# A change to a kernel

A Trainium2 kernel in raw Bass. Each change is traced through the code before it is run; then its result is given, and at the end why.

## The inputs

From the reference program:

~~~python
kernel_name = 'mk_rec_standalone_d1_rec_r8_21c91a'
~~~

The reference program's inputs, by name, type and shape:

~~~text
r_dense: float32 [512, 13]
r_sparse_idx: int32 [512, 26]
L0_rec_emb_tables: float32 [26, 12500, 64]
L0_rec_dw1: float32 [13, 64]
L0_rec_db1: float32 [64]
L0_rec_dw2: float32 [64, 64]
L0_rec_db2: float32 [64]
L0_rec_ow1: float32 [2079, 512]
L0_rec_ob1: float32 [512]
L0_rec_ow2: float32 [512, 256]
L0_rec_ob2: float32 [256]
L0_rec_ow3: float32 [256, 128]
L0_rec_ob3: float32 [128]
L0_rec_ow4: float32 [128, 1]
L0_rec_ob4: float32 [1]
~~~

## The kernel

This version passes the check below.

~~~python
from contextlib import ExitStack
import concourse.bass as bass
from concourse import mybir
B = 512
NF = 26
V = 12500
D = 64
ND = 13
NE = NF + 1
H1, H2, H3 = 512, 256, 128
P = 128
TILES = B // P
LAST = TILES - 1
FIELD_CHUNKS = NF // 2
QUAD = 32
GROUPS = [(0, 4), (4, 8), (8, 12), (12, 13)]
NG = len(GROUPS)
SLOTS = 7
QUAD_SLOTS = [6, 6, 7, 7]
PLACES = 4 * SLOTS
DENSE_PLACE = SLOTS - 1
IDLE_PLACE = 2 * SLOTS - 1
EVEN_PLACE = 2 * SLOTS
ODD_PLACES = [0, 1, 2, 3, 7, 8, 9, 10, 4, 5, 11, 12, 27]
ONES_ROW = PLACES
CHUNKS = FIELD_CHUNKS + SLOTS
W_GROUP = 4
W_GROUPS = CHUNKS // W_GROUP
BANK_FROM = [0, 72, P]
EARLY = LAST * P
Z1_STEPS = [(0, 1), (1, 2), (2, 4)]
STEPS = len(Z1_STEPS)
K1 = H1 // P
LAYER2_STEPS = [[(0, 0)], [(0, 1), (1, 0), (1, 1)], [(0, 2), (0, 3), (1, 2), (1, 3)]]
DENSE_X, DENSE_W1, DENSE_W2, DENSE_B1, DENSE_B2 = 0, B, B + D, B + 2 * D, B + 2 * D + 1
DENSE_COLS = B + 2 * D + 2
IDENT, OW2, OW3 = 0, P, P + 4 * H2
OW4 = OW3 + 2 * H3
OB2, OB3, OB4 = OW4 + 1, OW4 + 3, OW4 + 4
SMALL_COLS = OW4 + 5
F32 = mybir.dt.float32
I32 = mybir.dt.int32
ACT = mybir.ActivationFunctionType
ALU = mybir.AluOpType
def place(field):
    return EVEN_PLACE + field // 2 if field % 2 == 0 else ODD_PLACES[field // 2]
def build(nc, idx, tables, dense_pack, small_pack, w1, out):
    with ExitStack() as ctx:
        def sb(name, shape, dt=F32):
            return ctx.enter_context(nc.sbuf_tensor(name, shape, dt))
        def ps(name, shape):
            return ctx.enter_context(nc.psum_tensor(name, shape, F32))
        def sem(name):
            return ctx.enter_context(nc.semaphore(name))
        idx_raw = sb("idx_raw", [P, TILES, NF], I32)
        idx_wrap = sb("idx_wrap", [P, TILES, NF], I32)
        idx_pos = sb("idx_pos", [P, TILES, NF], I32)
        table_base = sb("table_base", [P, TILES, NF], I32)
        rows = sb("rows", [P, TILES, NF], I32)
        gathered = sb("gathered", [P, NF, D])
        dense_sb = sb("dense_sb", [D, DENSE_COLS])
        small = sb("small", [P, SMALL_COLS])
        dense_h = sb("dense_h", [D, B])
        dense_emb = sb("dense_emb", [D, B])
        w = sb("w", [P, CHUNKS, H1])
        emb = sb("emb", [P, P, PLACES])
        pairs = sb("pairs", [P, SLOTS, P])
        z1 = sb("z1", [P, H1])
        z1t = sb("z1t", [P, K1, B])
        z2t = sb("z2t", [P, H2 // P, B])
        z3t = sb("z3t", [P, B])
        y = sb("y", [1, B])
        ident = small[:, IDENT:IDENT + P]
        ow2 = small[:, OW2:OW2 + 4 * H2].rearrange("p (k n) -> p k n", k=4)
        ow3 = small[:, OW3:OW3 + 2 * H3].rearrange("p (k n) -> p k n", k=2)
        ow4 = small[:, OW4:OW4 + 1]
        turned = [ps(f"turned{i}", [P, 512]) for i in range(2)]
        acc = ps("acc", [P, H1])
        inter = [ps(f"inter{i}", [P, 512]) for i in range(2)]
        bank_a, bank_b, bank_c = (ps(f"bank_{x}", [P, 512]) for x in "abc")
        dense_mm1, dense_mm2 = bank_a[0:D, :], bank_b[0:D, :]
        idx_in = sem("idx_in")
        later_idx_in = sem("later_idx_in")
        base_made = sem("base_made")
        idx_step = sem("idx_step")
        rows_ready = sem("rows_ready")
        rows_done = sem("rows_done")
        dense_in = sem("dense_in")
        small_in = sem("small_in")
        w_in = [sem(f"w_in{i}") for i in range(W_GROUPS)]
        dense_mm = sem("dense_mm")
        dense_act = sem("dense_act")
        ones_set = sem("ones_set")
        group_in = [sem(f"group_in{g}") for g in range(NG)]
        group_turned = sem("group_turned")
        kept_act = sem("kept_act")
        kept_dve = sem("kept_dve")
        dense_placed = sem("dense_placed")
        inter_done = sem("inter_done")
        moved_act = sem("moved_act")
        moved_dve = sem("moved_dve")
        acc_done = sem("acc_done")
        z1_done = sem("z1_done")
        z1_turn = sem("z1_turn")
        z1t_done = sem("z1t_done")
        z2_mm = sem("z2_mm")
        z2_act = sem("z2_act")
        z2_dve = sem("z2_dve")
        z3_mm = sem("z3_mm")
        z3_act = sem("z3_act")
        y_mm = sem("y_mm")
        y_done = sem("y_done")
        y_out = sem("y_out")
        block = ctx.enter_context(nc.Block())
        def evens(g):
            c0, c1 = GROUPS[g]
            return emb[:, :, EVEN_PLACE + c0:EVEN_PLACE + c1].rearrange("p b c -> p c b")
        def odds(g):
            c0, c1 = GROUPS[g]
            if g == 2:
                return emb[0:D, :, 0:2 * SLOTS].rearrange("p b (h s) -> p h s b", s=SLOTS)[:, :, 4:6, :]
            first = ODD_PLACES[c0]
            return emb[0:D, :, first:first + c1 - c0].rearrange("p b c -> p c b")
        def turned_odds(g):
            c0, c1 = GROUPS[g]
            bank = turned[g % 2][D:P, 0:(c1 - c0) * P]
            if g == 2:
                return bank.rearrange("p (h s b) -> p h s b", h=2, s=2)
            return bank.rearrange("p (c b) -> p c b", b=P)
        def turned_all(g):
            c0, c1 = GROUPS[g]
            return turned[g % 2][:, 0:(c1 - c0) * P].rearrange("p (c b) -> p c b", b=P)
        def move(copy, k, quads):
            b0, b1 = BANK_FROM[k:k + 2]
            for j in quads:
                for q in range(4):
                    top = QUAD_SLOTS[q]
                    src = inter[k][QUAD * j:QUAD * j + PLACES, 0:(b1 - b0) // 4 * PLACES] \
                        .rearrange("p (n g) -> p n g", g=PLACES)[:, :, SLOTS * q:SLOTS * q + top]
                    dst = pairs[QUAD * q:QUAD * q + PLACES, 0:top, b0:b1] \
                        .rearrange("p s (n j) -> p n s j", j=4)[:, :, :, j]
                    last = copy(dst, src)
            return last
        @block.sync
        def _(sp):
            sp.dma_start(idx_raw[:, 0:1, :], idx[:, 0:1, :]).then_inc(idx_in, 16)
            sp.dma_start(idx_raw[:, 1:TILES, :], idx[:, 1:TILES, :]).then_inc(later_idx_in, 16)
            for g in range(W_GROUPS):
                groups = slice(g * W_GROUP, (g + 1) * W_GROUP)
                sp.dma_start(w[:, groups, :], w1[:, groups, :]).then_inc(w_in[g], 16)
            sp.wait_ge(y_done, 2)
            sp.dma_start(out, y[:]).then_inc(y_out, 16)
            sp.wait_ge(y_out, 16)
        @block.gpsimd
        def _(pool):
            nc.gpsimd.iota(table_base[:], pattern=[[0, TILES], [V, NF]], base=0,
                           channel_multiplier=0).then_inc(base_made, 1)
            pool.wait_ge(rows_ready, 1)
            for t in range(TILES):
                if t == 1:
                    pool.wait_ge(rows_done, 1)
                if t:
                    pool.wait_ge(inter_done, 2 * t)
                for g, (c0, c1) in enumerate(GROUPS):
                    for s in range(2 * c0, 2 * c1):
                        pool.indirect_dma_start(
                            out=gathered[:, s, :], out_offset=None, in_=tables,
                            in_offset=bass.IndirectOffsetOnAxis(ap=rows[:, t, s:s + 1], axis=0),
                        ).then_inc(group_in[g], 16)
        @block.tensor
        def _(pe):
            pe.wait_ge(dense_in, 16)
            nc.tensor.matmul(dense_mm1, dense_sb[0:ND, DENSE_W1:DENSE_W1 + D],
                             dense_sb[0:ND, DENSE_X:DENSE_X + B], start=True, stop=True).then_inc(dense_mm, 1)
            pe.wait_ge(dense_act, 1)
            nc.tensor.matmul(dense_mm2, dense_sb[:, DENSE_W2:DENSE_W2 + D],
                             dense_h[:], start=True, stop=True).then_inc(dense_mm, 1)
            pe.wait_ge(small_in, 16)
            def turn(t, g):
                c0, c1 = GROUPS[g]
                pe.wait_ge(group_in[g], (t + 1) * 2 * (c1 - c0) * 16)
                for c in range(c0, c1):
                    mm = nc.tensor.transpose(turned[g % 2][:, (c - c0) * P:(c - c0 + 1) * P],
                                             gathered[:, 2 * c:2 * c + 2, :].rearrange("p f d -> p (f d)"), ident)
                mm.then_inc(group_turned, 1)
            def kept(t, g):
                pe.wait_ge(kept_dve if g % 2 else kept_act, t * 2 + g // 2 + 1)
            def field_products(t, g):
                kept(t, g)
                if t == 0:
                    pe.wait_ge(w_in[g], 16)
                for c in range(*GROUPS[g]):
                    nc.tensor.matmul(acc[:], emb[:, :, place(2 * c)], w[:, c, :], start=(c == 0), stop=False)
            def interactions(t):
                pe.wait_ge(dense_placed, t + 1)
                kept(t, 3)
                for k in range(2):
                    for b in range(BANK_FROM[k], BANK_FROM[k + 1]):
                        j, n = b % 4, (b - BANK_FROM[k]) // 4
                        mm = nc.tensor.matmul(inter[k][QUAD * j:QUAD * j + PLACES, n * PLACES:(n + 1) * PLACES],
                                              emb[0:D, b, :], emb[0:D, b, :], start=True, stop=True)
                    mm.then_inc(inter_done, 1)
            def pair_product(t):
                if t == 0:
                    pe.wait_ge(w_in[W_GROUPS - 1], 16)
                pe.wait_ge(moved_act, t + 1)
                pe.wait_ge(moved_dve, t + 1)
                for s in range(SLOTS):
                    mm = nc.tensor.matmul(acc[:], pairs[:, s, :], w[:, FIELD_CHUNKS + s, :],
                                          start=False, stop=(s == SLOTS - 1))
                mm.then_inc(acc_done, 1)
            def z1_to_features(t, steps, banks):
                for step, (k0, k1) in enumerate(steps):
                    pe.wait_ge(z1_done, t + step + 1)
                    for k in range(k0, k1):
                        mm = nc.tensor.transpose(banks[step][:, (k - k0) * P:(k - k0 + 1) * P],
                                                 z1[:, k * P:(k + 1) * P], ident)
                    mm.then_inc(z1_turn, 1)
            def layer2(samples, done, steps, banks):
                n = samples.stop - samples.start
                for step, products in enumerate(steps):
                    pe.wait_ge(z1t_done, done + step + 1)
                    for m, k in products:
                        mm = nc.tensor.matmul(banks[m][:, 0:n], ow2[:, k, m * P:(m + 1) * P],
                                              z1t[:, k, samples], start=(k == 0), stop=(k == K1 - 1))
                        if k == K1 - 1:
                            mm.then_inc(z2_mm, 1)
            def layer3(samples, half, bank):
                n = samples.stop - samples.start
                pe.wait_ge(z2_act, half + 1)
                nc.tensor.matmul(bank[:, 0:n], ow3[:, 0, :], z2t[:, 0, samples], start=True, stop=False)
                pe.wait_ge(z2_dve, half + 1)
                nc.tensor.matmul(bank[:, 0:n], ow3[:, 1, :], z2t[:, 1, samples], start=False, stop=True) \
                  .then_inc(z3_mm, 1)
            def layer4(samples, half, bank):
                n = samples.stop - samples.start
                pe.wait_ge(z3_act, half + 1)
                nc.tensor.matmul(bank[0:1, 0:n], ow4, z3t[:, samples], start=True, stop=True).then_inc(y_mm, 1)
            early, late = slice(0, EARLY), slice(EARLY, B)
            for t in range(TILES):
                turn(t, 0)
                if t == LAST:
                    layer2(early, LAST - 1, [[(m, k) for m in range(2) for k in range(K1)]], (bank_a, bank_b))
                field_products(t, 0)
                turn(t, 1)
                if t == LAST:
                    layer3(early, 0, bank_c)
                field_products(t, 1)
                turn(t, 2)
                if t == LAST:
                    layer4(early, 0, bank_a)
                field_products(t, 2)
                turn(t, 3)
                interactions(t)
                field_products(t, 3)
                pair_product(t)
                if t < LAST:
                    z1_to_features(t, [(0, K1)], [bank_c])
            z1_to_features(LAST, Z1_STEPS, (bank_a, bank_b, bank_c))
            layer2(late, LAST, LAYER2_STEPS, (bank_a, bank_b))
            layer3(late, 1, turned[0])
            layer4(late, 1, turned[1])
        @block.scalar
        def _(act):
            act.dma_start(dense_sb[:], dense_pack).then_inc(dense_in, 16)
            act.dma_start(small[:], small_pack).then_inc(small_in, 16)
            act.wait_ge(dense_in, 16)
            act.wait_ge(dense_mm, 1)
            nc.scalar.activation(dense_h[:], dense_mm1, ACT.Relu,
                                 bias=dense_sb[:, DENSE_B1:DENSE_B1 + 1]).then_inc(dense_act, 1)
            act.wait_ge(dense_mm, 2)
            nc.scalar.activation(dense_emb[:], dense_mm2, ACT.Relu,
                                 bias=dense_sb[:, DENSE_B2:DENSE_B2 + 1]).then_inc(dense_act, 1)
            act.wait_ge(small_in, 16)
            def keep(t, g):
                act.wait_ge(group_turned, t * NG + g + 1)
                nc.scalar.activation(evens(g), turned_all(g), ACT.Copy)
                nc.scalar.activation(odds(g), turned_odds(g), ACT.Copy).then_inc(kept_act, 1)
            def dense_place(t):
                tile = slice(t * P, (t + 1) * P)
                nc.scalar.activation(emb[0:D, :, DENSE_PLACE], dense_emb[:, tile], ACT.Copy)
                nc.scalar.activation(pairs[0:D, SLOTS - 1, :], dense_emb[:, tile], ACT.Copy).then_inc(dense_placed, 1)
            def moves(t):
                for k in range(2):
                    act.wait_ge(inter_done, t * 2 + k + 1)
                    last = move(lambda dst, src: nc.scalar.activation(dst, src, ACT.Copy), k, (0, 1))
                last.then_inc(moved_act, 1)
            def z1_relu(t, steps):
                act.wait_ge(acc_done, t + 1)
                for k0, k1 in steps:
                    nc.scalar.activation(z1[:, k0 * P:k1 * P], acc[:, k0 * P:k1 * P], ACT.Relu).then_inc(z1_done, 1)
            def z2_relu(samples, half, bank):
                act.wait_ge(z2_mm, half * 2 + 1)
                nc.scalar.activation(z2t[:, 0, samples], bank[:, 0:samples.stop - samples.start], ACT.Relu,
                                     bias=small[:, OB2:OB2 + 1]).then_inc(z2_act, 1)
            def z3_relu(samples, half, bank):
                act.wait_ge(z3_mm, half + 1)
                nc.scalar.activation(z3t[:, samples], bank[:, 0:samples.stop - samples.start], ACT.Relu,
                                     bias=small[:, OB3:OB3 + 1]).then_inc(z3_act, 1)
            early, late = slice(0, EARLY), slice(EARLY, B)
            act.wait_ge(ones_set, 2)
            act.wait_ge(dense_act, 2)
            dense_place(0)
            for t in range(TILES):
                keep(t, 0)
                if t == LAST:
                    z2_relu(early, 0, bank_a)
                keep(t, 2)
                if t == LAST:
                    z3_relu(early, 0, bank_c)
                moves(t)
                z1_relu(t, Z1_STEPS if t == LAST else [(0, K1)])
                if t < LAST:
                    dense_place(t + 1)
            z2_relu(late, 1, bank_a)
            z3_relu(late, 1, turned[0])
        @block.vector
        def _(dve):
            dve.wait_ge(idx_in, 16)
            def row_numbers(n, tiles, done):
                nc.vector.tensor_scalar(idx_wrap[:, tiles, :], idx_raw[:, tiles, :], 0, V, ALU.is_lt, ALU.mult) \
                  .then_inc(idx_step, 1)
                dve.wait_ge(idx_step, n + 1)
                nc.vector.scalar_tensor_tensor(idx_pos[:, tiles, :], idx_raw[:, tiles, :], -V,
                                               idx_wrap[:, tiles, :], ALU.max, ALU.add).then_inc(idx_step, 1)
                dve.wait_ge(idx_step, n + 2)
                dve.wait_ge(base_made, 1)
                nc.vector.scalar_tensor_tensor(rows[:, tiles, :], idx_pos[:, tiles, :], V - 1,
                                               table_base[:, tiles, :], ALU.min, ALU.add).then_inc(done, 1)
            row_numbers(0, slice(0, 1), rows_ready)
            dve.wait_ge(later_idx_in, 16)
            row_numbers(2, slice(1, TILES), rows_done)
            nc.vector.memset(pairs[:], 1.0).then_inc(ones_set, 1)
            nc.vector.memset(emb[:, :, IDLE_PLACE], 0.0).then_inc(ones_set, 1)
            dve.wait_ge(small_in, 16)
            def keep(t, g):
                dve.wait_ge(group_turned, t * NG + g + 1)
                nc.vector.tensor_copy(evens(g), turned_all(g))
                nc.vector.tensor_copy(odds(g), turned_odds(g)).then_inc(kept_dve, 1)
            def moves(t):
                for k in range(2):
                    dve.wait_ge(inter_done, t * 2 + k + 1)
                    last = move(nc.vector.tensor_copy, k, (2, 3))
                last.then_inc(moved_dve, 1)
            def z1_features(t, steps, banks):
                for step, (k0, k1) in enumerate(steps):
                    dve.wait_ge(z1_turn, t + step + 1)
                    nc.vector.tensor_copy(z1t[:, k0:k1, t * P:(t + 1) * P],
                                          banks[step][:, 0:(k1 - k0) * P].rearrange("p (k b) -> p k b", b=P)) \
                      .then_inc(z1t_done, 1)
            def z2_relu(samples, half, bank):
                dve.wait_ge(z2_mm, half * 2 + 2)
                nc.vector.tensor_scalar(z2t[:, 1, samples], bank[:, 0:samples.stop - samples.start],
                                        small[:, OB2 + 1:OB2 + 2], 0.0, ALU.add, ALU.max).then_inc(z2_dve, 1)
            def outputs(samples, half, bank):
                dve.wait_ge(y_mm, half + 1)
                nc.vector.tensor_scalar(y[:, samples], bank[0:1, 0:samples.stop - samples.start],
                                        small[0:1, OB4:OB4 + 1], None, ALU.add).then_inc(y_done, 1)
            early, late = slice(0, EARLY), slice(EARLY, B)
            for t in range(TILES):
                if t == LAST:
                    z2_relu(early, 0, bank_b)
                keep(t, 1)
                if t == LAST:
                    outputs(early, 0, bank_a)
                keep(t, 3)
                moves(t)
                if t < LAST:
                    z1_features(t, [(0, K1)], [bank_c])
            z1_features(LAST, Z1_STEPS, (bank_a, bank_b, bank_c))
            z2_relu(late, 1, bank_b)
            outputs(late, 1, turned[1])
def lay_out(inputs):
    import numpy as np
    def given(name):
        return np.asarray(inputs[name])
    ow1 = given("L0_rec_ow1")
    w1 = np.zeros((P, CHUNKS, H1), ow1.dtype)
    fields = ow1[D:NE * D].reshape(FIELD_CHUNKS, P, H1)
    w1[:, 0:FIELD_CHUNKS] = fields.transpose(1, 0, 2)
    places = [DENSE_PLACE, *(place(s) for s in range(NF))]
    for g in range(1, NE):
        q, slot = divmod(places[g], SLOTS)
        for f in range(g):
            pair = NE * D + f * NE - f * (f + 1) // 2 + g - f - 1
            w1[QUAD * q + places[f], FIELD_CHUNKS + slot] = ow1[pair]
    w1[0:D, CHUNKS - 1] = ow1[0:D]
    w1[ONES_ROW, FIELD_CHUNKS] = given("L0_rec_ob1")
    dense_pack = np.zeros((D, DENSE_COLS), ow1.dtype)
    dense_pack[0:ND, DENSE_X:DENSE_X + B] = given("r_dense").T
    dense_pack[0:ND, DENSE_W1:DENSE_W1 + D] = given("L0_rec_dw1")
    dense_pack[:, DENSE_W2:DENSE_W2 + D] = given("L0_rec_dw2")
    dense_pack[:, DENSE_B1] = given("L0_rec_db1")
    dense_pack[:, DENSE_B2] = given("L0_rec_db2")
    small = np.zeros((P, SMALL_COLS), ow1.dtype)
    small[:, IDENT:IDENT + P] = np.eye(P, dtype=ow1.dtype)
    small[:, OW2:OW2 + 4 * H2] = given("L0_rec_ow2").reshape(4, P, H2).transpose(1, 0, 2).reshape(P, -1)
    small[:, OW3:OW3 + 2 * H3] = given("L0_rec_ow3").reshape(2, P, H3).transpose(1, 0, 2).reshape(P, -1)
    small[:, OW4:OW4 + 1] = given("L0_rec_ow4")
    small[:, OB2:OB2 + 2] = given("L0_rec_ob2").reshape(2, P).T
    small[:, OB3] = given("L0_rec_ob3")
    small[0, OB4] = given("L0_rec_ob4")[0]
    idx = given("r_sparse_idx").reshape(TILES, P, NF).transpose(1, 0, 2)
    return {
        "idx": np.ascontiguousarray(idx),
        "tables": given("L0_rec_emb_tables").reshape(NF * V, D),
        "dense_pack": dense_pack,
        "small_pack": small,
        "w1": w1,
    }
def kernel(**inputs):
    import concourse.bacc as bacc
    from concourse.bass_utils import run_bass_kernel_spmd
    nc = bacc.Bacc("TRN2", target_bir_lowering=False, num_devices=1)
    arrays = lay_out(inputs)
    args = [nc.dram_tensor(name, a.shape, mybir.dt.from_np(a.dtype), kind="ExternalInput").ap()
            for name, a in arrays.items()]
    out = nc.dram_tensor("out", (1, B), F32, kind="ExternalOutput").ap()
    build(nc, *args, out)
    got = run_bass_kernel_spmd(nc, [arrays], core_ids=[0])
    return got.results[0]["out"].reshape(B, 1)
~~~

## The check

Each version is built for the chip and then run in the instruction-level simulator with its race detector on. The run must end, and the outputs must be finite and agree with the reference within bounds. A version can fail by a data race, a semaphore race, a deadlock, NaN or inf, wrong values, a read of memory that it has not written, or a refusal by the build. The simulator fills memory that was never written with NaN and refuses most reads of bytes that still belong to an earlier tile. The race detector takes semaphore waits and drains, with what follows from them, as order. Queue order serves between TensorE's matmuls and transposes, except in the row-tile case below; on another engine it does not order a compute instruction's write after an earlier compute instruction's read, whatever the distance. It also counts as data races, when nothing orders them, two engines on one PSUM bank and 32-partition quadrant, reads included; two matmuls from different row tiles of one tiling mode into one bank and quadrant; and two Pool instructions in which different Q7 cores both read or both write the same 16 partitions, the cores being counted from each operand's start partition. A wait on an engine's compute instruction covers its earlier compute instructions. Most reads of SBUF or PSUM bytes last written under another tensor's name are refused, padding included.

## Change 1, to the kernel above

~~~diff
--- before.py
+++ after.py
@@ -186,13 +186,13 @@
             def kept(t, g):
                 pe.wait_ge(kept_dve if g % 2 else kept_act, t * 2 + g // 2 + 1)
             def field_products(t, g):
-                kept(t, g)
                 if t == 0:
                     pe.wait_ge(w_in[g], 16)
                 for c in range(*GROUPS[g]):
                     nc.tensor.matmul(acc[:], emb[:, :, place(2 * c)], w[:, c, :], start=(c == 0), stop=False)
             def interactions(t):
                 pe.wait_ge(dense_placed, t + 1)
+                kept(t, 2)
                 kept(t, 3)
                 for k in range(2):
                     for b in range(BANK_FROM[k], BANK_FROM[k + 1]):
@@ -239,23 +239,22 @@
             early, late = slice(0, EARLY), slice(EARLY, B)
             for t in range(TILES):
                 turn(t, 0)
-                if t == LAST:
-                    layer2(early, LAST - 1, [[(m, k) for m in range(2) for k in range(K1)]], (bank_a, bank_b))
+                kept(t, 0)
                 field_products(t, 0)
                 turn(t, 1)
-                if t == LAST:
-                    layer3(early, 0, bank_c)
-                field_products(t, 1)
                 turn(t, 2)
-                if t == LAST:
-                    layer4(early, 0, bank_a)
-                field_products(t, 2)
+                kept(t, 1)
                 turn(t, 3)
                 interactions(t)
-                field_products(t, 3)
+                for g in range(1, NG):
+                    field_products(t, g)
                 pair_product(t)
                 if t < LAST:
                     z1_to_features(t, [(0, K1)], [bank_c])
+                if t == LAST - 1:
+                    layer2(early, LAST - 1, [[(m, k) for m in range(2) for k in range(K1)]], (bank_a, bank_b))
+                    layer3(early, 0, bank_c)
+                    layer4(early, 0, bank_a)
             z1_to_features(LAST, Z1_STEPS, (bank_a, bank_b, bank_c))
             layer2(late, LAST, LAYER2_STEPS, (bank_a, bank_b))
             layer3(late, 1, turned[0])
@@ -303,15 +302,14 @@
             dense_place(0)
             for t in range(TILES):
                 keep(t, 0)
-                if t == LAST:
-                    z2_relu(early, 0, bank_a)
                 keep(t, 2)
-                if t == LAST:
-                    z3_relu(early, 0, bank_c)
                 moves(t)
                 z1_relu(t, Z1_STEPS if t == LAST else [(0, K1)])
                 if t < LAST:
                     dense_place(t + 1)
+                if t == LAST - 1:
+                    z2_relu(early, 0, bank_a)
+                    z3_relu(early, 0, bank_c)
             z2_relu(late, 1, bank_a)
             z3_relu(late, 1, turned[0])
         @block.vector
@@ -358,15 +356,14 @@
                                         small[0:1, OB4:OB4 + 1], None, ALU.add).then_inc(y_done, 1)
             early, late = slice(0, EARLY), slice(EARLY, B)
             for t in range(TILES):
-                if t == LAST:
-                    z2_relu(early, 0, bank_b)
                 keep(t, 1)
-                if t == LAST:
-                    outputs(early, 0, bank_a)
                 keep(t, 3)
                 moves(t)
                 if t < LAST:
                     z1_features(t, [(0, K1)], [bank_c])
+                if t == LAST - 1:
+                    z2_relu(early, 0, bank_b)
+                    outputs(early, 0, bank_a)
             z1_features(LAST, Z1_STEPS, (bank_a, bank_b, bank_c))
             z2_relu(late, 1, bank_b)
             outputs(late, 1, turned[1])
~~~

### Trace

1. The hunks in order.
 - `field_products` loses `kept(t, g)`; `interactions` gains `kept(t, 2)` (`kept_act`). Buffers: `emb`, `acc`.
 - The PE loop becomes turn 0, `kept(t, 0)`, field products 0, turn 1, turn 2, `kept(t, 1)`, turn 3, interactions, field products 1 to 3, pair product. Early `layer2`, `layer3`, `layer4` move from inside tile 3 to the end of tile 2. Buffers: `turned`, `bank_a/b/c`.
 - The scalar loop moves early `z2_relu` and `z3_relu` to the end of tile 2, after `dense_place(3)`.
 - The vector loop moves early `z2_relu` and `outputs` to the end of tile 2, after `z1_features(2)`.
 No tensor, shape or operand is new.

2. Do the transposes still wait for `turned` to be emptied? Groups 0 and 2 use `turned[0]`, groups 1 and 3 use `turned[1]`. At t=0, turn 2 comes after `kept(0, 0)`, `kept_act >= 1`; turn 3 comes after `kept(0, 1)`, `kept_dve >= 1`. Turn (1,0) rewrites `turned[0]` after `kept(0, 2)`, `kept_act >= 2`, now in `interactions`. Turn (1,1) follows `kept(0, 3)`, `kept_dve >= 2`. At t=3 the values are 7 and 7 before turns 2 and 3, then 8 and 8. Each wait meets the increment on the second copy of `keep`, and a wait on an engine's compute instruction covers its earlier compute instructions, so `evens` is included. Bank reuse is ordered.

3. Do PE and a reader share a bank meanwhile? While turn (t,1) writes `turned[1]`, ACT has finished with `turned[0]`. While turn 2 writes `turned[0]`, DVE may read `turned[1]`: another bank. Turn 3 writes `turned[1]` after DVE has finished group 1, while ACT may read `turned[0]`. The Trainium skill states that different banks do not collide, so this overlap is clean.

4. Do the field products still see finished `emb` columns? Group 0 has `kept(t, 0)` directly before it. Groups 1, 2, 3 run after `interactions`, behind waits for `kept(t,1)`, `kept(t,2)`, `kept(t,3)`. The columns are `place(2c) = 14 + c`, so 18..21, 22..25 and 26, which are the `evens(g)` slices. `interactions` reads `emb[0:D, b, :]` at all 28 places: the four groups, the dense place 6 (`dense_placed`), and idle place 13. The idle place was zeroed before `ones_set` reached 2, which ACT waits on before `dense_place(0)`. All writers are covered.

5. Can a later write reach `emb` while the delayed field products still read it? The next writers are `keep(t+1, g)`, waiting `group_turned >= 4(t+1)+g+1`. Those increments sit on PE transposes that follow field products 1 to 3 and pair product of tile t in the queue. Within a tile, `keep(t,1)` waits for turn 1, which follows field products 0. `dense_place(t+1)` runs after `z1_relu(t)`, which waits `acc_done >= t+1`, set by the last pair matmul, after the field products. That closes the write-after-read question, including `pairs[0:D, 6, :]`, which the same wait covers.

6. Is the `acc` sum intact? `start` is true only for c=0; c=1..3 follow, then transposes and inter matmuls in other banks, then c=4..12 and seven pair matmuls. The Trainium skill says `first_mm` clears bits only over its own bank and written quadrants, and `turned` and `inter` are separate full-bank tensors. The c=0 of tile t+1 follows `z1_to_features(t)`, which waits `z1_done >= t+1`, so ACT has read `acc`. Weights: `w_in[0]` to `w_in[3]` are waited at t=0 in field products, `w_in[4]` in `pair_product`; chunks 13 to 15 fall in group 3, already waited. Sound.

7. The moves now run beside field products 1 to 3. They read `inter` and write `pairs`; PE reads `emb`, `w` and writes `acc`. `pairs` was last read by pair product t-1, ahead of the `inter_done` increments in the queue. `inter` is rewritten only after `moved_act` and `moved_dve`. Pool's next gathers wait `inter_done >= 2(t+1)`, after all four turns, so `gathered` and the `group_in` counts stay ordered. No overlap.

8. Early layers at t=2: does the wait chain complete? PE: `z1_to_features(2)` waits `z1_done >= 3`, from `z1_relu(2)`; then `layer2` waits `z1t_done >= 3`, from `z1_features(2)`. `z2_mm` becomes 1 then 2. ACT, after `z1_relu(2)` and `dense_place(3)` (neither waits on the early layers), waits `z2_mm >= 1`, gives `z2_act` 1. DVE, after `z1_features(2)`, waits `z2_mm >= 2`, gives `z2_dve` 1. `layer3` gives `z3_mm` 1, ACT gives `z3_act` 1, `layer4` gives `y_mm` 1, DVE finishes `outputs`. Then `turn(3, 0)` frees ACT and turn (3,1) frees DVE. Every wait has its producer earlier; no cycle.

9. Are the three banks ordered? `bank_a/b` last held dense results: PE waited `dense_act >= 1`, and `dense_placed` follows the second dense read on ACT. `bank_c` was read by `z1_features(2)`, which is before `z1t_done` 3, and `layer3` follows it. ACT reads `bank_a` while PE fills `bank_b`: different banks. `layer4` writes `bank_a` after `z3_act`, which follows the `z2_relu` read on ACT.

10. DVE's early `outputs` read of `bank_a` is no longer followed by a nearby PE wait. Does `z1_to_features(3)` step 0 overwrite it too soon? Between them PE waits `kept_dve >= 7` in tile 3, then `moved_dve >= 4`, both signalled by DVE instructions after `outputs`. `bank_b` is covered by `z2_dve`, `bank_c` by `z3_act`. Closed.

11. Late thresholds: `z1_done` 4, 5, 6; `z1_turn` 4, 5, 6; `z1t_done` 4, 5, 6; `z2_mm` 3 and 4; `z3_mm` 2; `y_mm` 2; `y_done` 2. Each semaphore keeps one incrementing engine. Late `layer3` uses `turned[0]`, read by `keep(3,2)` and waited at `kept_act >= 8`; `layer4` uses `turned[1]`, waited at `kept_dve >= 8`. Sample ranges 0:384 and 384:512 are disjoint in `z2t`, `z3t` and `y`.

12. No fault survived. The riskiest access is `turn(t+1, 0)` overwriting `turned[0]` with the old per-group wait gone; the added `kept(t, 2)` in `interactions` closes it. The forecast is a pass.

Verdict before the run: it passes the check (chance of passing: 95 in 100).

### Result

The version passed the check. It also gave the right result on a Trainium2 chip.

## Why change 1 passed

A near version failed with a data race:

~~~text
RaceCondition: Single-core race (core 0)
READ(emb) without proper synchronization with prior op WRITE(emb) which is Activation instruction #9, but this READ is only synchronized with Activation instructions through #8.
Prior Instruction I-1162 : ACT Activation wait:S[group_turned]>=3 out=[dt.float32@emb_set+22:[[3584, 128], [1, 4], [28, 128]]] in=[dt.float32@turned0_set:[[512, 128], [1, 512]], 0, 1, 0] func=ActivationFunctionType.Copy 
[cut]
~~~

From that version to this one:

~~~diff
--- before.py
+++ after.py
@@ -187,5 +187,4 @@
                 pe.wait_ge(kept_dve if g % 2 else kept_act, t * 2 + g // 2 + 1)
             def field_products(t, g):
-                kept(t, g)
                 if t == 0:
                     pe.wait_ge(w_in[g], 16)
@@ -194,4 +193,5 @@
             def interactions(t):
                 pe.wait_ge(dense_placed, t + 1)
+                kept(t, 2)
                 kept(t, 3)
                 for k in range(2):
@@ -240,4 +240,5 @@
             for t in range(TILES):
                 turn(t, 0)
+                kept(t, 0)
                 field_products(t, 0)
                 turn(t, 1)
~~~

The place most easily broken is `interactions(t)`. Its matmuls read `emb[0:D, b, :]`, all 28 places, including 22 to 25, which ACT's `keep(t, 2)` writes through `evens(2)`. In the passing kernel before the change, `field_products(t, 2)` ran first and its `kept(t, g)` ordered that write. The change moves those products behind `interactions`, so the added `kept(t, 2)`, `kept_act >= 2t + 2`, must do it. `kept(t, 3)` waits on `kept_dve` and says nothing about ACT.

The near version lacked that line in `interactions`; its `kept(t, g)` stood in `field_products`, too late for group 2; group 3 still had `kept(t, 3)` in `interactions`. The message names the write as an Activation waiting `group_turned>=3`, to `emb_set+22` with count 4: `evens(2)` at t=0. The printed part does not name the reader; by the code it is an `interactions` matmul at t=0, since only TensorE reads `emb` and the products of group 2 had their own wait. "Only through #8" fits `kept(0, 0)`, which covers ACT through `odds(0)`, with `evens(2)` next as #9.

The deciding rule is the check's, shown by the message: PE may read ACT's bytes only after a wait covering that write. With `kept(t, 2)` and `kept(t, 3)` before the matmuls, the removed waits in `field_products` for groups 1 to 3 add nothing; group 0 has `kept(t, 0)` in the loop. The simulator run passed, and the chip run gave the right result.

The trace in hindsight. The forecast was right. Step 4 decided it: it lists the 28 places that `interactions` reads and finds every writer covered, though it ties `kept(t, 2)` chiefly to the later field products. Step 12 credits the same line with guarding `turned[0]`; the near run shows the access it guarded there was the `emb` read at places 22 to 25. Both uses hold in this version. Steps 8 and 10, on the early layers' wait chain and the reuse of `bank_a`, agree with the run ending without a race. Recounted values, 7 and 8 for `kept_act` and `kept_dve` at t=3 and 4, 5, 6 for `z1_done`, stand. None rested on left-out lines.

To carry over. When consumers that carried a wait are moved behind another reader of the same buffer, check that reader against every engine that writes the buffer: here a wait on `kept_dve` could not stand for one on `kept_act`.
